# A change to a kernel

A Trainium2 kernel in raw Bass. Each change is traced through the code before it is run; then its result is given, and at the end why.

## The inputs

The reference program's inputs, by name, type and shape:

~~~text
x: float32 [64, 128, 128]
ctx_768: float32 [64, 77, 96]
mask_1x1xSxS2_bk0: bool [1, 1, 128, 77]
L0_xattn_ln_gamma: float32 [128]
L0_xattn_ln_beta: float32 [128]
L0_xattn_Wq: float32 [128, 1024]
L0_xattn_Wkv: float32 [96, 2048]
L0_xattn_Wo: float32 [1024, 128]
L0_xattn_bo: float32 [128]
L0_ffn_ln_gamma: float32 [128]
L0_ffn_ln_beta: float32 [128]
L0_ffn_fc1_q: int32 [128, 512]
L0_ffn_fc1_scales: float32 [1, 512]
L0_ffn_fc1_bias: float32 [512]
L0_ffn_fc2_q: int32 [512, 128]
L0_ffn_fc2_scales: float32 [4, 128]
L0_ffn_fc2_bias: float32 [128]
L1_xattn_Wq: float32 [128, 512]
L1_xattn_Wk: float32 [96, 512]
L1_xattn_Wv: float32 [96, 512]
L1_xattn_Wo: float32 [512, 128]
L1_xattn_bo: float32 [128]
L1_ffn_W1: float32 [512, 128]
L1_ffn_b1: float32 [512]
L1_ffn_W2: float32 [128, 512]
L1_ffn_b2: float32 [128]
L2_xattn_Wq: float32 [128, 1024]
L2_xattn_Wk: float32 [96, 1024]
L2_xattn_Wv: float32 [96, 1024]
L2_xattn_Wo: float32 [1024, 128]
L2_xattn_bo: float32 [128]
L2_ffn_gate_W: float32 [128, 8]
L2_ffn_W1: float32 [8, 128, 64]
L2_ffn_b1: float32 [8, 64]
L2_ffn_W2: float32 [8, 64, 128]
L2_ffn_b2: float32 [8, 128]
L2_ffn_Ws1: float32 [128, 64]
L2_ffn_bs1: float32 [64]
L2_ffn_Ws2: float32 [64, 128]
L2_ffn_bs2: float32 [128]
L2_ffn_route_scale: float32 []
L3_xattn_Wq: float32 [128, 128]
L3_xattn_bq: float32 [128]
L3_xattn_Wk: float32 [96, 128]
L3_xattn_bk: float32 [128]
L3_xattn_Wv: float32 [96, 128]
L3_xattn_bv: float32 [128]
L3_ffn_W1: float32 [8, 128, 512]
L3_ffn_b1: float32 [8, 512]
L3_ffn_W2: float32 [8, 512, 128]
L3_ffn_b2: float32 [8, 128]
L3_ffn_Wr: float32 [128, 8]
L3_ffn_br: float32 [8]
L3_ffn_gamma: float32 [128]
L3_ffn_beta: float32 [128]
~~~

## The kernel

This version passes the check below. Parts that the changes do not touch are left out, as marked.

~~~python
from contextlib import ExitStack
from itertools import islice
import numpy as np
import concourse.bass as bass
import concourse.mybir as mybir
F32 = mybir.dt.float32
F32R = mybir.dt.float32r
BF16 = mybir.dt.bfloat16
U16 = mybir.dt.uint16
U8 = mybir.dt.uint8
ALU = mybir.AluOpType
ACT = mybir.ActivationFunctionType
AX = mybir.AxisListType
ds = bass.ds
P = 128
BATCH = 64
KEYS = 77
# ... lines 18 to 20 left out
GROUPS = BATCH // GT
# ... lines 22 to 24 left out
BANK = 512
# ... lines 26 to 39 left out
def for_groups(eng, body, peel=1):
# ... lines 41 to 43 left out
    for left in range(2 * peel - 1, -1, -1):
        body(GROUPS - 1 - left, 1 - left % 2, left)
def three_passes(eng, out, lhs, rhs, start=True, stop=True):
    eng.matmul(out, lhs[0], rhs[0], start=start, stop=False)
    eng.matmul(out, lhs[0], rhs[1], start=False, stop=False)
    return eng.matmul(out, lhs[1], rhs[0], start=False, stop=stop)
def bc(ap, n):
    return ap.unsqueeze(2).broadcast_to([ap.shape[0], ap.shape[1], n])
class Core:
    def __init__(self, nc, ctx, ins, out):
# ... lines 54 to 70 left out
        self.ps_s = ctx.enter_context(nc.psum_tensor("ps_s", [P, 3, BANK], F32))
        self.ps_p = ctx.enter_context(nc.psum_tensor("ps_p", [P, 2, BANK], F32))
        self.ps_t = ctx.enter_context(nc.psum_tensor("ps_t", [P, 2, BANK], F32))
        self.ps_o = ctx.enter_context(nc.psum_tensor("ps_o", [P, BANK], F32))
        self.counters = {}
        self.credits = []
    def sb(self, ctx, name, shape, dt):
        return ctx.enter_context(self.nc.sbuf_tensor(name, shape, dt))
    def bank(self, n):
        if n < 3:
            return self.ps_s[:, n, :]
        if n < 5:
            return self.ps_p[:, n - 3, :]
        return self.ps_t[:, n - 5, :] if n < 7 else self.ps_o[:, :]
# ... lines 85 to 103 left out
    def __init__(self, core, twice=False, bias=None, dest=None, once=False):
        self.dest = dest or (lambda g, k: core.z[:, k, :])
        self.core, self.twice, self.bias = core, twice, bias
# ... lines 107 to 125 left out
    def pool(self, eng, g, par=0):
        c, n = self.core, 0
        def step(ins):
            nonlocal n
            ins.then_inc(self.rstd_step.sem, 1)
            n += 1
            eng.wait_ge(self.rstd_step.sem, self.rstd_step.at(self.pool_steps * g + n))
        eng.wait_ge(self.aggr_ready.sem, self.aggr_ready.at(GT * g + GT))
        step(eng.tensor_tensor(c.ln_var[:, :], c.mean_var[:, :, 1], c.eps[:, :], ALU.add))
        step(eng.tensor_tensor(c.rstd[:, :], c.ln_var[:, :], c.neg_half[:, :], ALU.pow))
        if self.twice:
            step(eng.tensor_tensor(c.ln_var[:, :], c.mean_var[:, :, 1], c.rstd[:, :], ALU.mult))
            step(eng.tensor_tensor(c.ln_var[:, :], c.ln_var[:, :], c.rstd[:, :], ALU.mult))
            step(eng.tensor_tensor(c.ln_var[:, :], c.ln_var[:, :], c.eps[:, :], ALU.add))
            step(eng.tensor_tensor(c.rstd2[:, :], c.ln_var[:, :], c.neg_half[:, :], ALU.pow))
            step(eng.tensor_tensor(c.rstd[:, :], c.rstd[:, :], c.rstd2[:, :], ALU.mult))
            if self.once:
                step(eng.tensor_tensor(c.std2[:, par, :], c.ln_var[:, :], c.rstd2[:, :], ALU.mult))
# ... lines 144 to 168 left out
    def __init__(self, core, std2=None):
        self.core, self.mv, self.rstd, self.std2 = core, core.tail_mv, core.tail_rstd, std2
# ... lines 171 to 202 left out
    def pool(self, eng, g):
        c, cols = self.core, ds(GT * g, GT)
        eng.wait_ge(self.aggr_ready.sem, self.aggr_ready.at(GT * g + GT))
        eng.tensor_tensor(c.tail_var[:, :], self.mv[:, cols, 1], c.eps[:, :], ALU.add)\
           .then_inc(self.var_ready.sem, 1)
        eng.wait_ge(self.var_ready.sem, self.var_ready.at(g + 1))
        rstd, var = self.rstd[:, cols], c.tail_var[:, :]
        if self.std2:
            self.pool_twice(eng, g, rstd, var, cols)
        else:
            eng.tensor_tensor(rstd, var, c.neg_half[:, :], ALU.pow).then_inc(self.rstd_ready.sem, 1)
        self.wait(eng, g)
# ... lines 215 to 231 left out
    def __init__(self, core, tail, bias=None, dest=None, once=False):
        self.core, self.batch, self.bias, self.once = core, tail, bias, once
# ... lines 234 to 240 left out
    def pool(self, eng, g):
        pass
# ... lines 243 to 258 left out
class TailRanges:
    SUMMED = BATCH - GT
    def __init__(self, core, added, place):
        self.core, self.added = core, added
# ... lines 263 to 302 left out
    def root(self, eng, g):
        c, cols = self.core, ds(GT * g, GT)
        last = isinstance(g, int) and g == GROUPS - 1
        eng.wait_ge(self.root_step.sem, self.root_step.at(3 * g + 1))
        if last:
            eng.wait_ge(self.last_aggr.sem, self.last_aggr.at(GT))
            eng.tensor_tensor(self.var, self.mv[:, :, 1], c.eps[:, :], ALU.add).then_inc(self.root_step.sem, 1)
        else:
            eng.wait_ge(self.squared.sem, self.squared.at(GT * g + GT))
            eng.tensor_tensor(self.var, self.squares[:, cols], self.per[:, :], ALU.mult)\
               .then_inc(self.root_step.sem, 1)
            eng.wait_ge(self.root_step.sem, self.root_step.at(3 * g + 2))
            eng.tensor_tensor(self.var, self.var, c.eps[:, :], ALU.add).then_inc(self.root_step.sem, 1)
        eng.wait_ge(self.root_step.sem, self.root_step.at(3 * g + 2 + (0 if last else 1)))
        eng.tensor_tensor(self.rstd[:, cols], self.var, c.neg_half[:, :], ALU.pow).then_inc(self.root_step.sem, 1)
# ... lines 318 to 333 left out
        both = lambda a: a.unsqueeze(1).broadcast_to([P, 2, BATCH])
# ... lines 335 to 354 left out
        self.core = core
        ctx = core.ctx
        self.scope = ExitStack()
        core.ct_scope = ExitStack()
        ctx.callback(core.ct_scope.close)
        core.ct_hi = core.sb(core.ct_scope, "ct_hi", [CDIM, BATCH * KEYS], F32R)
        core.ct_lo = core.sb(core.ct_scope, "ct_lo", [CDIM, BATCH * KEYS], F32R)
# ... lines 362 to 390 left out
        eng.affine_select(out=c.ident[:, :], in_=c.ident[:, :], compare_op=ALU.not_equal, fill=1.0,
                          base=0, pattern=[[-1, P]], channel_multiplier=1)\
# ... lines 393 to 407 left out
                eng.wait_ge(self.lo_done.sem, self.lo_done.at(n - self.RING + 1))
            for j, b in enumerate(self.cols(n)):
                mm = eng.transpose(c.bank(n % self.RING)[0:CDIM, j * KEYS:(j + 1) * KEYS],
                                   self.rows[:, b, :], c.ident[0:KEYS, 0:KEYS])
            mm.then_inc(self.ctx_turned.sem, 1)
    def scalar(self, eng):
        c = self.core
        self.attention.fold_scalar(eng)
        for n in range(self.BANKS):
            w = len(self.cols(n)) * KEYS
            s = slice(self.PER * n * KEYS, self.PER * n * KEYS + w)
            eng.wait_ge(self.ctx_turned.sem, self.ctx_turned.at(n + 1))
            eng.activation(c.ct_hi[:, s], c.bank(n % self.RING)[0:CDIM, 0:w], ACT.Copy)\
               .then_inc(self.hi_done.sem, 1)
    def vector(self, eng):
        c = self.core
        self.attention.fold_vector(eng)
        for n in range(self.BANKS):
            w = len(self.cols(n)) * KEYS
            s = slice(self.PER * n * KEYS, self.PER * n * KEYS + w)
            eng.wait_ge(self.hi_done.sem, self.hi_done.at(n + 1))
            eng.tensor_tensor(c.ct_lo[:, s], c.bank(n % self.RING)[0:CDIM, 0:w], c.ct_hi[:, s].bitcast(F32),
                              ALU.subtract).then_inc(self.lo_done.sem, 1)
        eng.wait_ge(self.const_ready.sem, self.const_ready.at(5))
        eng.wait_ge(self.lo_done.sem, self.lo_done.at(self.BANKS))
        eng.sem_inc(self.done.sem, 1)
class CrossAttention(Phase):
    WIN = 8
    WINDOWS = BATCH // WIN
    KBLOCK = P // WIN
    BLOCKS = -(-KEYS // KBLOCK)
    RING = 4
    STAGES = 5
    PART = 8
    def __init__(self, core, name, heads, wq, wk, wv, wo, bo, before, twice=False,
                 gamma=None, beta=None, mask=None, setup=None, tail=False, early=None, known=None,
                 banks_free=None, split=False):
        self.core, self.name, self.heads, self.before = core, name, heads, before
        self.early, self.left, self.quant = early or (), None, None
        self.banks_free = banks_free
        self.setup = setup
        self.src = dict(wq=wq, wk=wk, wv=wv, wo=wo, bo=bo, gamma=gamma, beta=beta, mask=mask)
        self.masked, self.affine = mask is not None, gamma is not None
        H = heads
        self.rows = H * KEYS
        self.chunks = -(-self.rows // P)
        self.full = self.rows // P
        self.uses = -(-self.chunks // GT)
        self.banks = [6, 6, 4] if H == 16 else [4, 4]
        self.NB = len(self.banks)
        self.pairs = H // 2
        self.quads = H // 4
        self.vuses = self.BLOCKS * self.quads
        self.units = self.vuses // 2
        self.split, self.in_place = split, split and H == 16
        self.slots = 2 if self.in_place else self.STAGES
        self.first_rounds = self.units // self.STAGES
        self.rounds = self.units // self.slots
        self.key_plan = (4, 3, 2, 5, 4, 5, 2, 7) if H == 16 else (2, 2, 1, 2, 2, 2, 2, 3)
        self.val_plan = (3, 4, 4, 2, 3, 2, 2, 0) if H == 16 else (2, 1, 2, 1, 2, 2, 0, 0)
        self.ahead = self.in_place or H == 8
        if self.in_place:
            self.val_plan = (3, 3, 3, 3, 3, 3, 2, 0)
        self.plan = self.make_plan()
        self.tail = self.make_plan(last=True)
        self.early_keys = 2 * self.quads if self.in_place else 0
        self.lead = self.vuses + H + (0 if self.in_place else 2 * self.quads if self.ahead else self.key_plan[-1])
        self.first = self.lead + self.early_keys
        self.per_window = 2 * H + self.vuses
        self.proj_banks = ([core.ps_p[:, n, :] for n in range(2)] +
                           [core.ps_s[:, n, :] for n in range(self.NB, 3)])
        self.gcyc = GT * self.uses + 1
        sb, ctx = core.sb, ExitStack()
        self.scope = ctx
        n = lambda s: f"{name}_{s}"
        self.mt_hi = sb(ctx, n("mt_hi"), [CDIM, H, P], F32R)
        self.mt_lo = sb(ctx, n("mt_lo"), [CDIM, H, P], F32R)
        self.vo_hi = sb(ctx, n("vo_hi"), [CDIM, H, P], F32R)
        self.vo_lo = sb(ctx, n("vo_lo"), [CDIM, H, P], F32R)
        self.bias = sb(ctx, n("bias"), [P, P], F32)
        if self.affine:
            self.gb = sb(ctx, n("gamma_beta"), [P, 2], F32)
        if self.masked:
            self.mask_u8 = sb(ctx, n("mask_u8"), [P, KEYS], mybir.dt.uint8)
            self.mask_add = sb(ctx, n("mask_add"), [P, KEYS], F32)
            self.some_key = sb(ctx, n("some_key"), [P, 2], F32)
        if split:
            self.zt_hi = sb(ctx, n("zthi"), [P, 2, GT * P], F32R)
        else:
            self.zt = sb(ctx, n("zt"), [P, 2, GT * P], F32)
        self.e = sb(ctx, n("e"), [P, 2, self.rows], F32)
        self.pt = sb(ctx, n("pt"), [P, self.chunks, P], F32)
        self.val = sb(ctx, n("val"), [P, 2, self.chunks, P], F32)
        self.mx = sb(ctx, n("mx"), [P, 2, H], F32)
        self.sm = sb(ctx, n("sm"), [P, H], F32)
        self.rs = sb(ctx, n("rs"), [P, 2, H], F32)
        with ExitStack() as prep:
            self.wq = sb(prep, n("wq"), [P, H * HEAD], F32)
            self.wk = sb(prep, n("wk"), [CDIM, H * HEAD], F32)
            self.wv = sb(prep, n("wv"), [CDIM, H * HEAD], F32)
            self.wo = sb(prep, n("wo"), [P, self.pairs, P], F32)
            self.wt = sb(prep, n("wt"), [P, 2, P + 2 * CDIM], F32)
            if setup:
                setup.attention = self
                setup.rows = sb(prep, "ctx_rows", [KEYS, BATCH, CDIM], F32)
        if split:
            self.keys_hi, self.keys_lo = (sb(ctx, n("keys" + h), [P, 1 if self.in_place else 2, GT * H, KEYS], F32R)
                                          for h in ("hi", "lo"))
            self.zt_lo = sb(ctx, n("ztlo"), [P, 2, GT * P], F32R)
            self.unsplit = sb(ctx, n("unsplit"), [P, self.RING, GT, KEYS], F32)
        else:
            self.keys = sb(ctx, n("keys"), [P, 2, GT, H, KEYS], F32)
        self.ctw = [sb(ctx, n("window" + h), [CDIM, KEYS * self.WIN], F32R) for h in ("hi", "lo")]
        self.std2 = sb(ctx, n("std2"), [P, BATCH], F32) if tail and self.setup else None
# ... lines 522 to 524 left out
            self.stage_scope.close()
            ctx.close()
        self.v_dram = core.nc.dram_tensor(n("vals"), (self.WINDOWS, H, KEYS * self.WIN, P), F32,
                                          kind="Internal").ap()
        T = BATCH
        cl = core.claim
        self.loads = 2 * self.affine + self.masked
        self.w_loaded = cl("w_loaded", 16 * self.loads) if self.loads else None
        self.w_half = [cl(f"w_half{n}", 16 * 4) for n in range(2)]
        self.bias_loaded = cl("bias_loaded", 16)
        self.w_turned = cl("turned", self.pairs)
        self.wt_ready = cl("wt_ready", self.pairs)
        self.prod_done = cl("prod_done", self.pairs)
        self.hi_done = cl("split_hi", 4 * self.pairs)
        self.lo_done = cl("split_lo", 4 * self.pairs)
        self.mask_ready = cl("mask_ready", 4) if self.masked else None
        self.ln = TailLayerNorm(core, known, self.bias) if known else LayerNorm(core, twice, self.bias)
        self.next_stats = TailStats(core, self.std2) if tail else None
        uses = self.first + (self.WINDOWS - 1) * self.per_window + self.count_keys(self.tail)
        self.all_uses = uses
        self.window_ready = cl("window_ready", 2 * self.WINDOWS)
        self.proj_done = cl("proj_done", uses)
        self.proj_copied = cl("proj_copied", uses)
        tn = GROUPS * self.gcyc
        self.t_done = cl("t_done", tn)
        self.t_copied = cl("t_copied", tn, credit=2, owner="scalar")
        self.stored = [cl(f"vals_stored{s}", 16 * (self.first_rounds + self.rounds * (self.WINDOWS - 1)
                                                   if s < self.slots else self.first_rounds))
                       for s in range(self.STAGES)]
        self.val_in = [cl(f"val_in{s}", 32 * T // 2) for s in range(2)]
        if split:
            keys = self.first - self.vuses + (self.WINDOWS - 1) * 2 * H + self.count_keys(self.tail)
            self.key_high = cl("key_high", keys - (self.lead - self.vuses))
            self.key_split = cl("key_split", keys)
            self.zt_split = cl("zt_split", GROUPS)
        self.scores_ready = cl("scores_ready", self.NB * T)
        self.max_ready = cl("max_ready", self.NB * T)
        self.shifted = cl("shifted", self.NB * T)
        self.scores_masked = cl("scores_masked", self.NB * T) if self.masked else None
        self.scores_read = self.scores_masked if self.masked else self.shifted
        self.exp_ready = cl("exp_ready", T)
        self.norm_steps = 3 if self.masked else 2
        self.norm_step = cl("norm_step", self.norm_steps * T)
        self.prob_parts = self.uses if self.masked else 1
        self.probs_ready = cl("probs_ready", self.prob_parts * T)
        self.sum_done = cl("sum_done", T)
        self.res_done = cl("res_done", T, credit=2, owner="vector")
        self.done = cl("phase_done", 1)
    def head_span(self, b):
        h0 = sum(self.banks[:b])
        return h0, self.banks[b]
    def make_plan(self, last=False):
        if self.ahead:
            return self.make_plan_ahead(last)
        plan, place, v, h = [], 0, 0, self.key_plan[-1]
        for i in range(self.WIN):
            if i in (3, 7):
                h = 0
            mine = []
            if not last or i < 3:
                for _ in range(self.key_plan[i]):
                    mine.append(("k", h, place))
                    h, place = h + 1, place + 1
            if not last:
                for _ in range(self.val_plan[i]):
                    mine.append(("v", v, place))
                    v, place = v + 1, place + 1
            plan.append(mine)
        return plan
    def freed_by(self, k, par):
        q = self.quads
        if self.in_place and par == 0:
            return [2 * k, 2 * k + 1, 2 * k + 8, 2 * k + 9]
        return [q * k + j for j in range(q)]
    def make_plan_ahead(self, last):
        plan, place, v = [], 0, 0
        for i in range(self.WIN):
            keys = [("k", h) for h in self.freed_by((i + 2) % GT, self.key_group(i) % 2) if not last or i < 2]
            values = [] if last else [("v", v + n) for n in range(self.val_plan[i])]
            v += len(values)
            units = values + keys if self.in_place else keys + values
            plan.append([(kind, n, place + m) for m, (kind, n) in enumerate(units)])
            place += len(units)
        return plan
    @staticmethod
    def count_keys(plan):
        return sum(kind == "k" for mine in plan for kind, _, _ in mine)
    def key_number(self, w, place, last=False):
        plan = self.tail if last else self.plan
        before = sum(kind == "k" and p < place for mine in plan for kind, _, p in mine)
        return self.first - self.vuses + 2 * self.heads * w + before
    def keys_for(self, w, par, b, last):
# ... lines 617 to 625 left out
        return self.heads + 2 * self.heads * w + self.heads * par + max(map(order.index, range(h0, h0 + nh)))
# ... lines 627 to 640 left out
    def stage_of(self, w, u):
# ... lines 642 to 644 left out
        places = [self.stage[:, 0, :], self.stage[:, 1, :], self.e[:, 0, 0:width], self.e[:, 1, 0:width],
                  self.pt[:, 0:width // P, :].rearrange("p i d -> p (i d)")]
# ... lines 647 to 676 left out
    def t_use(self, w, i, j, last):
        par, k = i // GT, i % GT
        n = 1 + 2 * self.gcyc * w + self.gcyc * par + self.uses * k + j
# ... lines 680 to 682 left out
    def z_use(self, w, par):
        return 1 + 2 * self.gcyc * w + self.gcyc * par + 2 * self.uses
    def load_weights(self, eng):
        s, w, pairs = self.src, self.heads * HEAD // 2, self.pairs // 2
# ... lines 687 to 692 left out
    def sync(self, eng):
# ... lines 694 to 699 left out
        with self.core.nc.allow_non_contiguous_dma("single columns"):
# ... lines 701 to 703 left out
            if self.masked:
# ... lines 705 to 710 left out
        if self.next_stats and not self.setup:
# ... lines 712 to 718 left out
        for t in range(BATCH - 2):
# ... lines 720 to 725 left out
            if self.next_stats and self.setup and t + 2 == self.WIN * (self.WINDOWS - 1):
# ... lines 727 to 748 left out
    def products_bank(self, p, s):
        return (self.core.ps_s if p % 2 == 0 else self.core.ps_p)[0:CDIM, s, :]
# ... lines 751 to 762 left out
    def project(self, eng, w, i, what, last):
        kind, n, place = what
        ring = len(self.proj_banks)
        older = place - ring if place >= ring else max(p for p in range(self.per_window) if p % ring == place)
        user = self.use(w if place >= ring else w - 1, older)
        eng.wait_ge(self.proj_copied.sem, self.proj_copied.at(user + 1))
        bank = self.proj_banks[place % ring]
        if kind == "k":
            self.project_keys(eng, bank, 2 * w + self.key_group(i), n)
        else:
            self.project_values(eng, bank, w + 1, n)
    def turn_z(self, eng, g, u, slot):
        c = self.core
        eng.wait_ge(self.ln.z_ready.sem, self.ln.z_ready.at(GT * g + GT))
        eng.wait_ge(self.t_copied.sem, self.t_copied.free(u))
        for k in range(GT):
            mm = eng.transpose(c.ps_t[:, slot, k * P:(k + 1) * P], c.z[:, k, :], c.ident[:, :])
        mm.then_inc(self.t_done.sem, 1)
    def turn_chunks(self, eng, j, src, use, slot):
        c = self.core
        eng.wait_ge(self.t_copied.sem, self.t_copied.free(use))
        for i in range(GT * j, min(GT * j + GT, self.chunks)):
            w = min(P, self.rows - P * i)
            mm = eng.transpose(c.ps_t[0:w, slot, (i % GT) * P:(i % GT + 1) * P],
                               src[:, P * i:P * i + w], c.ident[:, :])
        mm.then_inc(self.t_done.sem, 1)
    def scores(self, eng, t, b, par, k, first=False):
        c = self.core
        h0, nh = self.head_span(b)
        if not first:
            eng.wait_ge(self.scores_read.sem, self.scores_read.at(self.NB * (t - 1) + b + 1))
        o, cols = c.ps_s[:, b, 0:nh * KEYS], slice(k * P, k * P + P)
        if self.split:
            mm = three_passes(eng, o, [z[:, par, cols] for z in (self.zt_hi, self.zt_lo)],
                              [self.batch_of(keys, par, k, b) for keys in (self.keys_hi, self.keys_lo)])
        else:
            mm = eng.matmul(o, self.zt[:, par, cols], self.keys[:, par, k, h0:h0 + nh, :], start=True, stop=True)
        mm.then_inc(self.scores_ready.sem, 1)
    def weighted_sum(self, eng, w, i, last, chunks):
        c, t = self.core, self.WIN * w + i
        if 0 in chunks:
            eng.wait_ge(self.val_in[i % 2].sem, self.val_in[i % 2].at(32 * (self.WIN // 2 * w + i // 2 + 1)))
            eng.wait_ge(self.res_done.sem, self.res_done.at(t))
        for n in chunks:
            r = min(P, self.rows - P * n)
            if n % GT == 0:
                eng.wait_ge(self.t_copied.sem, self.t_copied.at(self.t_use(w, i, n // GT, last) + 1))
            mm = eng.matmul(c.ps_o[:, (i % 2) * P:(i % 2 + 1) * P], self.pt[0:r, n, :],
                            self.val[0:r, i % 2, n, :], start=(n == 0), stop=(n == self.chunks - 1))
        if self.chunks - 1 in chunks:
            mm.then_inc(self.sum_done.sem, 1)
    def fold_tensor(self, eng):
        c = self.core
        def turn_weights(p):
            cols = slice(P * p, P * p + P)
            if p % (self.pairs // 2) == 0:
                half = self.w_half[p // (self.pairs // 2)]
                eng.wait_ge(half.sem, half.at(16 * 4))
            if p >= 2:
                eng.wait_ge(self.wt_ready.sem, self.wt_ready.at(p - 1))
            o = c.ps_t[:, p % 2, :]
            eng.transpose(o[:, 0:P], self.wq[:, cols], c.ident[:, :])
            eng.transpose(o[:, P:P + CDIM], self.wk[:, cols], c.ident[0:CDIM, 0:CDIM])
            eng.transpose(o[:, P + CDIM:P + 2 * CDIM], self.wv[:, cols], c.ident[0:CDIM, 0:CDIM])\
               .then_inc(self.w_turned.sem, 1)
        def products(p):
            eng.wait_ge(self.wt_ready.sem, self.wt_ready.at(p + 1))
            if p == 1 and not self.setup:
                eng.wait_ge(self.before.sem, self.before.at(1))
            if p >= 2:
                eng.wait_ge(self.lo_done.sem, self.lo_done.at(4 * (p - 1)))
            wt = self.wt[:, p % 2, :]
            for s in range(2):
                r = slice(HEAD * s, HEAD * s + HEAD)
                o = self.products_bank(p, s)
                eng.matmul(o[:, 0:P], wt[r, P:P + CDIM], wt[r, 0:P], start=True, stop=True)
                mm = eng.matmul(o[:, P:2 * P], wt[r, P + CDIM:P + 2 * CDIM], self.wo[r, p, :],
                                start=True, stop=True)
            mm.then_inc(self.prod_done.sem, 1)
        turn_weights(0)
        for p in range(self.pairs):
            if p + 1 < self.pairs:
                turn_weights(p + 1)
            products(p)
        eng.wait_ge(self.lo_done.sem, self.lo_done.at(4 * self.pairs))
        eng.wait_ge(self.hi_done.sem, self.hi_done.at(4 * self.pairs))
    def tensor(self, eng):
        c, H = self.core, self.heads
        if not self.setup:
            if self.banks_free:
                claim, n = self.banks_free
# ... lines 854 to 871 left out
        for k in range(2):
            for b in range(self.NB):
                self.scores(eng, k, b, 0, k, first=k == 0)
        for n in range(self.early_keys):
# ... lines 876 to 878 left out
            self.project_keys(eng, c.ps_p[:, n % 2, :], 1, self.freed_by(n // self.quads, 1)[n % self.quads])
        def window(w, last):
            for i in range(self.WIN):
# ... lines 882 to 893 left out
                for j in range(self.uses):
                    if j < self.prob_parts:
                        eng.wait_ge(self.probs_ready.sem, self.probs_ready.at(self.prob_parts * t + j + 1))
# ... lines 897 to 900 left out
                    if j < self.uses - 1:
                        project_next()
                if not (ends and k >= 2):
                    if k == 2:
                        eng.wait_ge(self.t_copied.sem, self.t_copied.at(self.z_use(w, par) + 1))
                    for b in range(self.NB):
# ... lines 907 to 913 left out
                        project_next(scored=b == self.NB - 1)
# ... lines 915 to 919 left out
                for j in range(self.uses):
                    self.weighted_sum(eng, w, i, last, range(GT * j, min(GT * j + GT, self.chunks)))
                    project_next(self.WIN if j == self.uses - 1 else 1, scored=True)
# ... lines 923 to 946 left out
    def copy_proj(self, eng, w, i, what, last):
        kind, n, place = what
        u, bank = self.use(w, place), self.proj_banks[place % len(self.proj_banks)]
# ... lines 950 to 976 left out
    def exponentials(self, eng, t, par):
        eng.wait_ge(self.shifted.sem, self.shifted.at(self.NB * (t + 1)))
# ... lines 979 to 995 left out
    def scalar(self, eng):
        c, H = self.core, self.heads
# ... lines 998 to 1010 left out
        for n in range(self.early_keys):
            self.keep_keys(eng, self.lead + n, c.ps_p[:, n % 2, :], self.heads + n, (self.heads + n) % self.RING)
        if self.in_place:
            eng.wait_ge(self.stored[4].sem, self.stored[4].at(16 * self.first_rounds))
        def window(w, last):
            for i in range(self.WIN):
# ... lines 1017 to 1031 left out
                for j in range(self.uses):
                    self.copy_chunks(eng, j, self.pt, self.t_use(w, i, j, last), self.t_slot(i, j, last))
                    if j < self.uses - 1:
# ... lines 1035 to 1037 left out
                copy_next(self.NB, 1)
# ... lines 1039 to 1052 left out
    def bank_of(self, t, par, b):
        h0, nh = self.head_span(b)
        by_head = lambda a: a.rearrange("p (h k) -> p h k", h=nh)
        return (slice(h0, h0 + nh), by_head(self.core.ps_s[:, b, 0:nh * KEYS]),
                by_head(self.e[:, par, h0 * KEYS:(h0 + nh) * KEYS]))
    def maxima(self, eng, t, par, banks):
        for b in banks:
            heads, src, _ = self.bank_of(t, par, b)
            eng.wait_ge(self.scores_ready.sem, self.scores_ready.at(self.NB * t + b + 1))
            eng.tensor_reduce(self.mx[:, par, heads], src, AX.X, ALU.max).then_inc(self.max_ready.sem, 1)
    def masked_maxima(self, eng, t, par, banks):
        def maximum(b):
            heads, _, dest = self.bank_of(t, par, b)
            eng.wait_ge(self.scores_masked.sem, self.scores_masked.at(self.NB * t + b + 1))
            eng.tensor_reduce(self.mx[:, par, heads], dest, AX.X, ALU.max).then_inc(self.max_ready.sem, 1)
        def subtract(b):
            heads, _, dest = self.bank_of(t, par, b)
            eng.wait_ge(self.max_ready.sem, self.max_ready.at(self.NB * t + b + 1))
            eng.tensor_tensor(dest, dest, bc(self.mx[:, par, heads], KEYS), ALU.subtract)\
               .then_inc(self.shifted.sem, 1)
        for b in banks:
            _, src, dest = self.bank_of(t, par, b)
            mask = self.mask_add[:, :].unsqueeze(1).broadcast_to([P, self.banks[b], KEYS])
            eng.wait_ge(self.scores_ready.sem, self.scores_ready.at(self.NB * t + b + 1))
            eng.tensor_tensor(dest, src, mask, ALU.add).then_inc(self.scores_masked.sem, 1)
            if b >= 1:
                maximum(b - 1)
        if self.NB - 1 in banks:
            maximum(self.NB - 1)
            for b in range(self.NB):
                subtract(b)
    def shift(self, eng, t, par, found=0):
        if self.masked:
            self.masked_maxima(eng, t, par, range(found, self.NB))
            return
        self.maxima(eng, t, par, range(found, self.NB))
        for b in range(self.NB):
            heads, src, dest = self.bank_of(t, par, b)
            eng.wait_ge(self.max_ready.sem, self.max_ready.at(self.NB * t + b + 1))
            eng.tensor_tensor(dest, src, bc(self.mx[:, par, heads], KEYS), ALU.subtract)\
               .then_inc(self.shifted.sem, 1)
    def normalise(self, eng, t, par):
        H = self.heads
        e = self.e[:, par, :].rearrange("p (h k) -> p h k", h=H)
        st, n = self.norm_step, self.norm_steps
        eng.wait_ge(self.exp_ready.sem, self.exp_ready.at(t + 1))
        eng.tensor_reduce(self.sm[:, :], e, AX.X, ALU.add).then_inc(st.sem, 1)
        eng.wait_ge(st.sem, st.at(n * t + 1))
        eng.reciprocal(self.rs[:, par, :], self.sm[:, :]).then_inc(st.sem, 1)
        eng.wait_ge(st.sem, st.at(n * t + 2))
        if self.masked:
            eng.tensor_scalar(self.rs[:, par, :], self.rs[:, par, :], self.some_key[:, 1:2], None, ALU.mult)\
               .then_inc(st.sem, 1)
            return
        eng.tensor_tensor(e, e, bc(self.rs[:, par, :], KEYS), ALU.mult).then_inc(self.probs_ready.sem, 1)
    def weigh_masked(self, eng, t, par):
        e = self.e[:, par, :].rearrange("p (h k) -> p h k", h=self.heads)
        eng.wait_ge(self.norm_step.sem, self.norm_step.at(self.norm_steps * (t + 1)))
        ends = [0] + [-(-min(BANK * (j + 1), self.rows) // KEYS) for j in range(self.uses)]
        for first, end in zip(ends, ends[1:]):
            heads = slice(first, end)
            eng.tensor_tensor(e[:, heads, :], e[:, heads, :], bc(self.rs[:, par, heads], KEYS), ALU.mult)\
               .then_inc(self.probs_ready.sem, 1)
    def residual(self, eng, t, k):
        c = self.core
        eng.wait_ge(self.sum_done.sem, self.sum_done.at(t + 1))
        xt = c.x[:, ds(t, 1), :].rearrange("p a d -> p (a d)")
        eng.tensor_tensor(xt, c.ps_o[:, (k % 2) * P:(k % 2 + 1) * P], xt, ALU.add)\
           .then_inc(self.res_done.sem, 1)
    def split_first_keys(self, eng):
        for u in range(self.vuses, self.lead):
            g, h = (u - self.vuses) // self.heads, (u - self.vuses) % self.heads
            eng.wait_ge(self.proj_copied.sem, self.proj_copied.at(u + 1))
            bank = self.core.bank(u % 5)[:, 0:GCOLS].rearrange("p (b k) -> p b k", b=GT)
            eng.tensor_tensor(self.unit_of(self.keys_lo, g % 2, h), bank,
                              self.unit_of(self.keys_hi, g % 2, h).bitcast(F32), ALU.subtract)\
               .then_inc(self.key_split.sem, 1)
    def split_zt(self, eng, g, par, u, slot):
        eng.wait_ge(self.t_copied.sem, self.t_copied.at(u + 1))
        eng.tensor_tensor(self.zt_lo[:, par, :], self.core.ps_t[:, slot, :],
                          self.zt_hi[:, par, :].bitcast(F32), ALU.subtract).then_inc(self.zt_split.sem, 1)
    def fold_vector(self, eng):
        for p in range(self.pairs):
            for s, w in [(s, w) for s in range(2) for w in range(2)]:
                eng.wait_ge(self.hi_done.sem, self.hi_done.at(4 * p + 2 * s + 2))
                h, l = ((self.mt_hi, self.mt_lo), (self.vo_hi, self.vo_lo))[w]
                eng.scalar_tensor_tensor(out=l[:, 2 * p + s, :],
                                         in0=self.products_bank(p, s)[:, w * P:(w + 1) * P],
                                         scalar=(HEAD ** -0.5, 1.0)[w],
                                         in1=h[:, 2 * p + s, :].bitcast(F32), op0=ALU.mult,
                                         op1=ALU.subtract).then_inc(self.lo_done.sem, 1)
    def vector(self, eng):
        c = self.core
        eng.wait_ge(self.before.sem, self.before.at(1))
        if self.masked:
            eng.wait_ge(self.w_loaded.sem, self.w_loaded.at(16 * self.loads))
            m = self.mask_ready
            eng.tensor_scalar(self.mask_add[:, :], self.mask_u8[:, :], -1.0, 1e30, ALU.add, ALU.mult)\
               .then_inc(m.sem, 1)
            eng.tensor_reduce(self.some_key[:, 0:1], self.mask_u8[:, :], AX.X, ALU.add).then_inc(m.sem, 1)
            eng.wait_ge(m.sem, m.at(2))
            eng.reciprocal(self.some_key[:, 1:2], self.some_key[:, 0:1]).then_inc(m.sem, 1)
            eng.wait_ge(m.sem, m.at(3))
            eng.tensor_scalar(self.some_key[:, 1:2], self.some_key[:, 1:2], 0.0, 1.0, ALU.mult, ALU.add)\
               .then_inc(m.sem, 1)
            eng.wait_ge(m.sem, m.at(4))
        if not self.setup:
            self.ln.vector_stats(eng, 0)
        if not self.setup:
            self.fold_vector(eng)
        if self.setup:
# ... lines 1164 to 1178 left out
        def body(g, par, left):
            last = left == 0
            for k in range(GT):
# ... lines 1182 to 1187 left out
                found = int(left <= 1 and not (last and k >= 2) and (last or self.heads == 16 and k >= 2))
                (self.masked_maxima if self.masked else self.maxima)(eng, t + 2, k % 2, range(found))
                if more:
                    self.normalise(eng, t + 1, (k + 1) % 2)
                if not (last and k >= 2):
                    self.shift(eng, t + 2, k % 2, found)
                if self.split and k == 1 and not last:
                    u = 1 + self.gcyc * g + 2 * self.uses
                    self.split_zt(eng, g + 1, 1 - par, u, (1 + self.gcyc * par + 2 * self.uses) % 2)
                self.residual(eng, t, k)
                if left > 1 and k == GT - 1:
                    self.ln.vector_stats(eng, g + 2)
                if self.next_stats and t > 0:
                    eng.wait_ge(self.res_done.sem, self.res_done.at(t))
                    self.next_stats.tile(eng, t - 1)
                if self.left and last and k > 0:
                    self.left.vector(eng, t - 1)
                elif self.left and not last and k == GT - 1:
                    self.left.extremes(eng, g)
                if self.next_stats and self.setup and last:
                    self.after.prepare(eng, k)
        if self.next_stats:
            for g in range(GROUPS):
                body(g, g % 2, GROUPS - 1 - g)
        else:
            for_groups(eng, body)
        eng.wait_ge(self.res_done.sem, self.res_done.at(BATCH))
        if self.next_stats:
            self.next_stats.tile(eng, BATCH - 1)
        if self.left:
            self.left.vector(eng, BATCH - 1)
        eng.sem_inc(self.done.sem, 1)
    def gpsimd(self, eng):
        eng.wait_ge(self.before.sem, self.before.at(1))
        if self.next_stats and not self.setup:
            self.after.clear(eng)
        self.copy_window(eng, 0)
        self.ln.pool(eng, 0)
        eng.wait_ge(self.bias_loaded.sem, self.bias_loaded.at(16))
        self.ln.pool_bias(eng, 0)
        if self.left:
            self.left.gpsimd(eng)
            self.quant.over_partitions(eng, 0)
        if self.masked:
            self.ln.pool(eng, 1)
        eng.wait_ge(self.proj_done.sem, self.proj_done.at(self.vuses))
        self.copy_window(eng, 1)
        if self.next_stats and not self.setup and not self.split:
            self.after.split_weights(eng)
        v_last = max(place for mine in self.plan for kind, _, place in mine if kind == "v")
        if self.masked:
            self.gpsimd_masked(eng, v_last)
            return
        if self.split:
            self.gpsimd_split(eng, v_last)
            return
        def groups(w, more):
            for g in (2 * w + 1, 2 * w + 2):
                self.ln.pool(eng, g)
                self.ln.pool_bias(eng, g)
                if self.next_stats and g >= 2:
                    self.next_stats.pool(eng, g - 2)
                if self.left and not (isinstance(g, int) and g < 3):
                    self.left.root(eng, g - 3)
            if more:
                eng.wait_ge(self.proj_done.sem, self.proj_done.at(self.use(w, v_last) + 1))
                eng.wait_ge(self.probs_ready.sem, self.probs_ready.at(self.WIN * (w + 1)))
                self.copy_window(eng, w + 2)
        if self.next_stats:
            for w in range(self.WINDOWS - 2):
                groups(w, True)
        else:
            first = 0
            if self.left:
                groups(0, True)
                first = 1
            with eng.Fori(first, self.WINDOWS - 2) as w:
                groups(w, True)
        groups(self.WINDOWS - 2, False)
        self.ln.pool(eng, GROUPS - 1)
        self.ln.pool_bias(eng, GROUPS - 1)
        if self.next_stats:
            for g in range(GROUPS - 3, GROUPS):
                self.next_stats.pool(eng, g)
        if self.left:
            for g in range(GROUPS - 4, GROUPS):
                self.left.root(eng, g)
    def gpsimd_masked(self, eng, v_last):
        self.weigh_masked(eng, 0, 0)
        for t in range(BATCH):
            g, k = t // GT, t % GT
            if t + 1 < BATCH:
                self.weigh_masked(eng, t + 1, (k + 1) % 2)
            if k == 1 and g + 1 < GROUPS:
                self.ln.pool_bias(eng, g + 1)
            elif k == 2 and g >= 1:
                self.next_stats.pool(eng, g - 1)
            elif k == 3:
                w = t // self.WIN
                if g % 2 == 1 and w + 2 < self.WINDOWS:
                    eng.wait_ge(self.proj_done.sem, self.proj_done.at(self.use(w, v_last) + 1))
                    self.copy_window(eng, w + 2)
                if g + 2 < GROUPS:
                    self.ln.pool(eng, g + 2)
        self.next_stats.pool(eng, GROUPS - 1)
    def split_keys(self, eng, u, n, par, h):
        src = self.unsplit[:, n % self.RING, :, :]
        hi, lo = self.unit_of(self.keys_hi, par, h), self.unit_of(self.keys_lo, par, h)
        eng.wait_ge(self.proj_copied.sem, self.proj_copied.at(u + 1))
        eng.tensor_copy(hi, src).then_inc(self.key_high.sem, 1)
        eng.wait_ge(self.key_high.sem, self.key_high.at(n - (self.lead - self.vuses) + 1))
        eng.tensor_tensor(lo, src, hi.bitcast(F32), ALU.subtract).then_inc(self.key_split.sem, 1)
    def gpsimd_split(self, eng, v_last):
        for n in range(self.early_keys):
            self.split_keys(eng, self.lead + n, self.lead - self.vuses + n, 1,
                            self.freed_by(n // self.quads, 1)[n % self.quads])
        self.ln.pool(eng, 1)
        if self.next_stats:
            self.after.split_weights(eng)
        def window(w, more, last):
            for i in range(self.WIN):
                if more and i == self.WIN - 1:
                    eng.wait_ge(self.proj_done.sem, self.proj_done.at(self.use(w, v_last) + 1))
                    self.copy_window(eng, w + 2)
                for kind, h, place in self.plan_of(i, last):
                    if kind == "k":
                        self.split_keys(eng, self.use(w, place), self.key_number(w, place, last),
                                        self.key_group(i) % 2, h)
                g = 2 * w + 1 + i // GT
                if last and i >= GT:
                    break
                if i % GT == 2:
                    self.ln.pool_bias(eng, g)
                    if self.left and g >= 3:
                        self.left.root(eng, g - 3)
                    if self.next_stats and g >= 2:
                        self.next_stats.pool(eng, g - 2)
                elif i % GT == 3 and g + 1 < GROUPS:
                    self.ln.pool(eng, g + 1)
        for w in range(self.WINDOWS):
            window(w, w + 2 < self.WINDOWS, w == self.WINDOWS - 1)
        if self.next_stats:
            for g in range(GROUPS - 2, GROUPS):
                self.next_stats.pool(eng, g)
        if self.left:
            for g in range(GROUPS - 3, GROUPS):
                self.left.root(eng, g)
    def copy_window(self, eng, w):
# ... lines 1336 to 1340 left out
class Hidden(Phase):
    RING = 4
    row_bias = False
    def setup(self, before, widths, func, ln):
        core = self.core
        self.before, self.widths, self.func = before, widths, func
# ... lines 1347 to 1349 left out
        G, C = GROUPS, self.C
# ... lines 1351 to 1376 left out
    def hidden(self, eng, g, par, first=False):
# ... lines 1378 to 1390 left out
    def output(self, eng, g, par, tiles=range(GT)):
# ... lines 1392 to 1425 left out
    def copy_zt(self, eng, g, par, first=False):
# ... lines 1427 to 1436 left out
    def activate(self, eng, g, par, first=False):
# ... lines 1438 to 1460 left out
    def apply_gates(self, eng, g, par, which=range(5)):
# ... lines 1462 to 1475 left out
    def vector_walk(self, eng):
        self.keep_once(eng, 1, 1)
        def step(g, par, left):
            if left > 1:
                self.ln.vector_z(eng, g + 2)
            if self.next_stats and g > 0:
                eng.wait_ge(self.added.sem, self.added.at(g))
                self.next_stats.moments(eng, g - 1)
# ... lines 1484 to 1493 left out
            if self.next_stats and g > 0:
                self.next_stats.aggregate(eng, g - 1)
            self.add_output(eng, g, par)
        if self.next_stats:
# ... lines 1498 to 1503 left out
        if self.next_stats:
            self.next_stats.vector(eng, GROUPS - 1)
# ... lines 1506 to 1513 left out
class SiluFfn(Hidden):
# ... lines 1515 to 1517 left out
    def __init__(self, core, before, attention):
        self.core = core
# ... lines 1520 to 1522 left out
        attention.after = self
# ... lines 1524 to 1540 left out
        self.setup(before, [P] * C, ACT.Silu, TailLayerNorm(core, attention.next_stats, once=True))
        self.next_stats = TailStats(core)
# ... lines 1543 to 1594 left out
    def gpsimd(self, eng):
        for g in range(GROUPS):
            self.next_stats.pool(eng, g)
# ... lines 1598 to 1620 left out
        self.core, self.before = core, before
# ... lines 1622 to 1644 left out
        self.left = attention.left = TailRanges(core, attention.res_done,
                                                lambda g, k, a, b: self.h[:, last - 1 - g, k, a:b])
# ... lines 1647 to 1781 left out
        c, C, left = self.core, self.C, self.left
# ... lines 1783 to 1860 left out
        for_groups(eng, step, peel=2)
# ... lines 1862 to 1885 left out
        def hidden(g, par, first=False):
# ... lines 1887 to 1901 left out
        for_groups(eng, step, peel=2)
# ... lines 1903 to 1946 left out
        for_groups(eng, step, peel=2)
# ... lines 1948 to 1968 left out
        for_groups(eng, step, peel=2)
class TopTwo:
    def __init__(self, core, ctx, name, chain, parts=P, tiles=BATCH):
# ... lines 1972 to 2000 left out
class GatedFfn(Hidden):
    E = 8
    H = 64
# ... lines 2004 to 2008 left out
    def __init__(self, core, before, attention):
        self.core = core
# ... lines 2011 to 2014 left out
        E, H = self.E, self.H
        self.attention, attention.after = attention, self
# ... lines 2017 to 2040 left out
        self.setup(before, [P] * 4 + [H], ACT.Gelu, TailLayerNorm(core, attention.next_stats))
# ... lines 2042 to 2057 left out
        uses = 5 * G
        self.ring_done = cl("gate_turned", uses)
        self.ring_taken = cl("gate_taken", uses, credit=2, owner="vector")
# ... lines 2061 to 2134 left out
        use = self.logit_use(g)
# ... lines 2136 to 2153 left out
        use = self.gate_use(g, j)
# ... lines 2155 to 2223 left out
        eng.activation(score, score, ACT.Exp, scale=-1.0).then_inc(self.exp_ready.sem, 1)
# ... lines 2225 to 2252 left out
        use = self.logit_use(g)
# ... lines 2254 to 2266 left out
    def weigh(self, eng, n):
        do = lambda ins: self.chain.step(eng, ins)
        best, first = self.top.best, self.top.first
        do(eng.tensor_tensor(first[:, 0, :], best[:, 0, :], best[:, 1, :], ALU.add))
        do(eng.reciprocal(first[:, 0, :], first[:, 0, :]))
        for j in range(2):
            do(eng.tensor_tensor(best[:, j, :], best[:, j, :], first[:, 0, :], ALU.mult))
            one = self.top.one[j][:, :, :]
            do(eng.tensor_tensor(one, one, bc(best[:, j, :], 8), ALU.mult))
        gate = self.gate[:, :, :]
        do(eng.tensor_tensor(gate, self.top.one[0][:, :, :], self.top.one[1][:, :, :], ALU.add))
        hi, lo = (self.gates[:, n % 2, :, s, :] for s in range(2))
        if n >= 2:
            eng.wait_ge(self.rows_turned.sem, self.rows_turned.at(2 * n - 2))
        do(eng.tensor_copy(hi, gate))
        do(eng.tensor_tensor(lo, gate, hi.bitcast(F32), ALU.subtract))
        eng.sem_inc(self.gates_ready.sem, 1)
    def apply_gates(self, eng, g, j):
        use = self.gate_use(g, j)
# ... lines 2286 to 2289 left out
    def vector(self, eng):
# ... lines 2291 to 2309 left out
        self.weigh(eng, 0)
# ... lines 2311 to 2315 left out
        for g in range(GROUPS):
# ... lines 2317 to 2329 left out
            if block:
                self.weigh(eng, n)
# ... lines 2332 to 2371 left out
class WideAttention(Phase):
    MEANS_BANK = 1
    def __init__(self, core, before, gated):
        self.core, self.before, gated.wide = core, before, self
# ... lines 2376 to 2385 left out
        self.pt = sb(ctx, n("pt"), [KEYS, 2, GT, P], F32)
# ... lines 2387 to 2394 left out
        self.scores_ready = cl("scores_ready", G)
# ... lines 2396 to 2416 left out
    def tensor(self, eng):
        c = self.core
        eng.wait_ge(self.w.ready.sem, self.w.ready.at(1))
        def prepare(g, par, first=False):
# ... lines 2421 to 2442 left out
        def scores(g, par, first=False):
# ... lines 2444 to 2458 left out
        def step(g, par, left):
# ... lines 2460 to 2473 left out
            for k in range(GT):
                mm = eng.matmul(c.bank(7)[:, k * P:(k + 1) * P], self.pt[:, par, k, :], self.v[:, par, k, :],
# ... lines 2476 to 2481 left out
    def scalar(self, eng):
# ... lines 2483 to 2502 left out
        def step(g, par, left):
# ... lines 2504 to 2506 left out
            eng.activation(self.pt[:, par].rearrange("p k t -> p (k t)"), c.bank(6)[0:KEYS, :], ACT.Copy)\
# ... lines 2508 to 2562 left out
        self.core, self.before = core, before
# ... lines 2564 to 2703 left out
        def finish(g, par, beta_added=False):
# ... lines 2705 to 2785 left out
        def output(u, j, g, par, last=False):
# ... lines 2787 to 2827 left out
        def copy_zt(g, par, first=False):
# ... lines 2829 to 2874 left out
        def make_z(g, par, tiles=range(GT)):
# ... lines 2876 to 2886 left out
        eng.scalar_tensor_tensor(out=self.zmean[:, :], in0=c.bank(3)[:, 0:BATCH], scalar=-1.0 / P,
                                 in1=self.zmean[:, :], op0=ALU.mult, op1=ALU.add)\
# ... lines 2889 to 2945 left out
        def y_sum(g, par, first=False):
# ... lines 2947 to 2972 left out
        def step(g, par, left, first=False, second=False):
# ... lines 2974 to 3029 left out
        core = Core(nc, ctx, ins, out)
# ... lines 3031 to 3055 left out
def build_phases(core):
# ... lines 3057 to 3068 left out
    add(SiluFfn, attention=phases[-1])
    for name, heads in (("L1", 8), ("L2", 16)):
        ahead = phases[-1]
        add(CrossAttention, "a" + name[1], heads, *(i[f"{name}_xattn_{w}"] for w in ("Wq", "Wk", "Wv", "Wo", "bo")),
            tail=name == "L2", early=[(ahead.before, 1)] if name == "L1" else ahead.places_read,
            known=ahead.next_stats if name == "L1" else None,
# ... lines 3075 to 3077 left out
    add(GatedFfn, attention=phases[-1])
    add(WideAttention, gated=phases[-1])
    add(RoutedFfn, wide=phases[-1])
# ... lines 3081 to 3113 left out
~~~

## The check

Each version is built for the chip and then run in the instruction-level simulator with its race detector on. The run must end, and the outputs must be finite and agree with the reference within bounds. A version can fail by a data race, a semaphore race, a deadlock, NaN or inf, wrong values, a read of memory that it has not written, or a refusal by the build. The simulator fills memory that was never written with NaN and refuses most reads of bytes that still belong to an earlier tile.

## Change 1, to the kernel above

~~~diff
--- before.py
+++ after.py
@@ -474,8 +474,9 @@
         self.lead = self.vuses + H + (0 if self.in_place else 2 * self.quads if self.ahead else self.key_plan[-1])
         self.first = self.lead + self.early_keys
         self.per_window = 2 * H + self.vuses
-        self.proj_banks = ([core.ps_p[:, n, :] for n in range(2)] +
-                           [core.ps_s[:, n, :] for n in range(self.NB, 3)])
+        self.proj_banks = [core.ps_p[:, n, :] for n in range(2)] + [core.ps_s[:, 2, :] if H == 8 else core.ps_o[:, :]]
+        unused = self.banks[-1] * KEYS
+        self.sums = [core.ps_o[:, n * P:(n + 1) * P] if H == 8 else core.ps_s[:, 2, unused:unused + P] for n in range(2)]
         self.gcyc = GT * self.uses + 1
         sb, ctx = core.sb, ExitStack()
         self.scope = ctx
@@ -807,7 +808,7 @@
             r = min(P, self.rows - P * n)
             if n % GT == 0:
                 eng.wait_ge(self.t_copied.sem, self.t_copied.at(self.t_use(w, i, n // GT, last) + 1))
-            mm = eng.matmul(c.ps_o[:, (i % 2) * P:(i % 2 + 1) * P], self.pt[0:r, n, :],
+            mm = eng.matmul(self.sums[i % 2], self.pt[0:r, n, :],
                             self.val[0:r, i % 2, n, :], start=(n == 0), stop=(n == self.chunks - 1))
         if self.chunks - 1 in chunks:
             mm.then_inc(self.sum_done.sem, 1)
@@ -1117,7 +1118,7 @@
         c = self.core
         eng.wait_ge(self.sum_done.sem, self.sum_done.at(t + 1))
         xt = c.x[:, ds(t, 1), :].rearrange("p a d -> p (a d)")
-        eng.tensor_tensor(xt, c.ps_o[:, (k % 2) * P:(k % 2 + 1) * P], xt, ALU.add)\
+        eng.tensor_tensor(xt, self.sums[k % 2], xt, ALU.add)\
            .then_inc(self.res_done.sem, 1)
     def split_first_keys(self, eng):
         for u in range(self.vuses, self.lead):
~~~

### Trace

1. Hunk 1: `proj_banks` keeps two `ps_p` banks. For H == 8 the third stays `ps_s[:, 2, :]`. For H == 16 a third, `ps_o`, appears where there were only two. `unused` = 4 * 77 = 308. `self.sums` is the two `ps_o` halves for H == 8, and `ps_s[:, 2, 308:436]` twice for H == 16. Hunk 2: `weighted_sum` writes `self.sums[i % 2]`. Hunk 3: `residual` reads `self.sums[k % 2]`.

2. H == 8. `banks` = [4, 4], NB = 2, so the old list was also two `ps_p` banks plus `ps_s` bank 2. The sums are the same `ps_o` columns as before. Nothing changes there.

3. Shapes for H == 16. Scores of block 2 fill 4 * 77 = 308 columns, the sum fills 308 to 435, below 512. One matmul output stays in one bank. `residual` has one PSUM input and one SBUF input, legal on VectorE. Columns do not overlap the scores.

4. Is one sum buffer enough where there were two halves? `weighted_sum` for t waits `self.res_done.at(t)`, meaning residuals 0 to t-1 have completed. Sum t therefore starts after residual t-1 has read the slice. That wait closes the single-buffer question.

5. Projection ring, 3 long. `vuses` = 5 * 4 = 20, `per_window` = 32 + 20 = 52. Place 0: `older` = 51; place 1: 49; place 2: 50. Places 3 and up wait for place - 3. Writer and copier both take `place % len(self.proj_banks)`. Across a window, place 51 uses bank 0 and the next place 0 waits for it.

6. First trip of that ring, in-place case: the eight early keys end with n = 7 in `ps_p` bank 1. If `use(-1, p)` is `first` - 52 + p (its body is left out), place 1 waits only through number first-3, short of n = 7 at first-1. But place 0, issued earlier on the same queue, waits for 51, that is first-1. The queue is held until that copy finishes, so place 1 is covered by place 0's wait.

7. Does the new sharing of `ps_s` bank 2 break accumulation? `start=(n == 0)` clears the written-bits of the bank, and so does a score matmul. The printed loop finishes all chunks of sum t after scores of t+2, with only projections between, which go to `ps_p` and `ps_o`. A finished score group needs no bits any more. Values survive this.

8. Next, engines meeting in bank 2. Tensor order in a middle trip t = 10: transposes of probabilities for 10, scores of 12 for b = 0, 1, 2, then `weighted_sum` for 10. Scores b = 2 raise `scores_ready` to 3 * 12 + 3 = 39. Then the sum waits `val_in`, `res_done.at(10)` and `t_copied` for the chunks of 10.

9. Vector order in trip 10: `normalise` for 11, `shift` for 12, `residual` for 10. The shift reads `ps_s[:, 2, 0:308]` once in the reduce or mask add after `scores_ready` 39, and again in `subtract` when unmasked. `res_done` reached 10 at residual 9, before all of this. So the tensor queue may write columns 308 to 435 of bank 2 while VectorE reads columns 0 to 307.

10. Does any wait of the sum cover that read? `t_copied` is ScalarE's copy of probabilities of 10, made ready by `normalise` of 10 in trip 9. `val_in` is a DMA. Neither follows `shift` of 12. On the tensor queue, `scores_read` for 12 is waited for only by scores of 13, in the next trip. Nothing printed orders the two.

11. The Trainium skill's PSUM page says a TensorE write and a VectorE read in one bank and quadrant collide even at disjoint columns, and asks for guards by bank. All 128 partitions are touched by both, so quadrants do not separate them.

12. The other direction: scores of 13, b = 2, wait for `scores_read` 3 * 12 + 3 = 39, fired by shift of 12, before residual 10 in vector order. `probs_ready` for 11 also precedes residual 10. So that score write is not ordered with residual 10's read of the same bank either. The lines at 882-893 and 907-913 are left out; they could hold a wait for this direction.

13. Remaining places: `ps_o` as projection bank in H == 16 is no longer used by the sums, and its reuse waits on `proj_copied`. No cycle of waits appears.

14. Weighing: arithmetic and ring hold. The sum write to `ps_s` bank 2 beside the vector's read of the scores occurs in every ordinary trip of a 16-head attention, with no wait between. The forecast is a PSUM bank conflict reported as a data race.

Verdict before the run: it fails with a data race (chance of passing: 7 in 100).

### Result

The version failed with a data race.

~~~text
PsumBankConflict: PSUM bank conflict (core 0): DVE READ(ps_s) and the earlier PE WRITE(ps_s) both use PSUM bank 2, partitions 0-31, and nothing orders them: the earlier instruction is PE instruction #297 and engine DVE is only synchronized with PE instructions through #284.
Prior Instruction I-17384 :  PE Matmult out=[dt.float32@ps_s_set+1332:[[1536, 128], [1, 128]]] in=[dt.float32@a0_val_set+768:[[2560, 128], [1, 128]], dt.float32@a0_pt_set+768:[[1280, 128], [1, 128]]] start_tensor_calc=False stop_tensor_calc=False tile_size=(128, 128) tile_position=(0, 0) 
Current Instruction I-8466 : DVE TensorTensor wait:S[scores_ready]>=9 out=[dt.float32@a0_e_set+924:[[2464, 128], [1, 308]]] in=[dt.float32@ps_s_set+1024:[[1536, 128], [1, 308]], dt.float32@a0_mask_add_set:[[77, 128], [0, 4], [1, 77]]] op=AluOpType.add  update:S[scores_masked]++1
~~~

## Trying a fix

Step 10 found it: `ps_s_set+1332` is bank 2 column 308, the sum of tile 0; `scores_ready` >= 9 is 3 * 2 + 3, `masked_maxima` of tile 2. Guard both directions, the sum by `scores_read`, and step 12's score write by `res_done`.

~~~diff
--- before.py
+++ after.py
@@ -793,4 +793,6 @@
         if not first:
             eng.wait_ge(self.scores_read.sem, self.scores_read.at(self.NB * (t - 1) + b + 1))
+        if b == 2 and not (isinstance(t, int) and t < 2):
+            eng.wait_ge(self.res_done.sem, self.res_done.at(t - 2))
         o, cols = c.ps_s[:, b, 0:nh * KEYS], slice(k * P, k * P + P)
         if self.split:
@@ -803,4 +805,7 @@
         c, t = self.core, self.WIN * w + i
         if 0 in chunks:
+            if self.heads == 16:
+                seen = self.WIN * w + (min(i + 3, self.WIN) if last else i + 3)
+                eng.wait_ge(self.scores_read.sem, self.scores_read.at(self.NB * seen))
             eng.wait_ge(self.val_in[i % 2].sem, self.val_in[i % 2].at(32 * (self.WIN // 2 * w + i // 2 + 1)))
             eng.wait_ge(self.res_done.sem, self.res_done.at(t))
~~~

Sum t now follows every score read through tile t + 2, capped at 64 tiles; block 2 of scores t follows residual t - 3. Printed vector order puts the shift before the residual and the tensor queue puts scores t + 2 before sum t, so no cycle shows. A cycle is possible if left-out scalar code copies projections issued after sum t before the exponentials of t + 1. The next phase's first use of bank 2 is also unseen. Passing remains likelier. Chance of passing: 74 in 100.

The patched version failed with a data race.

~~~text
PsumBankConflict: PSUM bank conflict (core 0): DVE READ(ps_s) and the earlier PE WRITE(ps_s) both use PSUM bank 2, partitions 0-31, and nothing orders them: the earlier instruction is PE instruction #2921 and engine DVE is only synchronized with PE instructions through #2912. Two engines may not access one 2048-byte PSUM bank within the same 32-partition quadrant at the same time, reads included and whether or not their bytes overlap (here partitions 0-127 on PE and 0-127 on DVE): the bank is one single-ported RAM per partition and the hardware does not arbitrate. On trn2 the NEFF runs to completion and NRT reports TRAINIUM_NC_ERROR_TYPE_PSUM_COLLISION (NRT_EXEC_COMPLETED_WITH_ERR, code 1004), a colliding read can return corrupted data and a colliding Activation or DVE write is mostly dropped; measured for every pairing of a PE write, an Activation read or write and a DVE read or write in one block, clean across quadrants and across banks. Order the two with a semaphore wait, or put them on different banks. (neuron-cc's scheduler fences such pairs, in a pass concourse does not run; T
~~~

### A second try, on top of the first

The first fault is gone: the run passes PE #297 and stops near PE #2921. Another fault of the same kind, which the first hid, now shows, and the first patch fell short of it. The message is cut before the instructions, so this is a count. Inside the attention every bank-2 pair is ordered: scores and sums by `scores_read` and `res_done`. Counting from #303, the end of sum 0, 64 trips of a0 end near #2900. Likely #2912 closes sum 63, which `residual` waits for by `sum_done`, and #2921 is one of the next phase's first writes to bank 2. `after.prepare` suggests that this phase starts before `done`. Hunk 3 moved the last residual's read into that bank. The tensor queue must wait for residual 63 on leaving; `weighted_sum` is a printed place that serves both 16-head attentions.

~~~diff
--- before.py
+++ after.py
@@ -818,4 +818,6 @@
         if self.chunks - 1 in chunks:
             mm.then_inc(self.sum_done.sem, 1)
+            if self.heads == 16 and last and i == self.WIN - 1:
+                eng.wait_ge(self.res_done.sem, self.res_done.at(BATCH))
     def fold_tensor(self, eng):
         c = self.core
~~~

After sum 63 the tensor queue waits until all 64 residuals have completed, so no later phase can write bank 2 beside the last one. A deadlock would need vector work before residual 63 that waits for the next phase's matmuls; the message's sync point, likely sum 63 itself, speaks against that. The instruction count is approximate and the second 16-head attention has not yet been reached in a run, so some risk stays. Chance of passing: 77 in 100.

The patched version passed the check.

The pass confirms that the added order suffices in the simulator; the patched version was not run on a chip. It does not confirm which residual and write met: the second try guessed at left-out lines. This is a cure that keeps the third projection bank. It gives up overlap: sums wait for score reads, block 2 scores for residuals, and the tensor queue for residual 63, even before work outside bank 2. The `res_done` wait in `scores` was never tested alone. No further printed place shows the slip.

## Why change 1 failed

The deciding rule is in both the message and the Trainium skill's PSUM page: two engines on one bank and quadrant need an order, even at disjoint columns. Before the change, 16-head sums had `c.ps_o` to themselves in the tile loop, guarded by `sum_done` and `res_done`, while the scores in `ps_s` bank 2 were guarded by `scores_ready` and `scores_read`. Sharing a bank requires order across those two pairs.

The rule for the second fault is that the order must also hold where the tensor queue leaves the phase. The last residual now reads a bank that later work may reuse, and a guard inside `scores` cannot help once no scores are left. That reading of the second conflict is likely, not shown.

A chip would be exposed too: by that page an overlap raises `PSUM_COLLISION` and the reader mostly gets wrong data. Not run.

The trace in hindsight. The forecast was right, and steps 8 to 11 decided it.

Step 12 says "`probs_ready` for 11 also precedes residual 10". That fails for the masked attention, the kind that failed: there `weigh_masked` raises it on GpSimd, and only `normalise` of 11 precedes residual 10 on VectorE. Step 10 makes the same slip in "made ready by `normalise` of 10"; its conclusion is unchanged. The reverse pair, residual 10 beside scores of 13, was never reported by itself and rested partly on left-out lines; the patched version orders it with `res_done`.

The trace weighed the tile loop and did not look at the end of the phase, where the second conflict likely lay. Step 6 rested on the left-out body of `use`. The first result settles step 10's doubt about the sum's waits for the reported pair only.

To carry over. When a matmul output moves into free columns of a PSUM bank that another engine reads or writes, check that the accesses are ordered in both directions by bank and quadrant, and again where the phase hands the bank on, because disjoint columns protect nothing.
